# A change to a kernel

A Trainium2 kernel in raw Bass. Each change is traced through the code before it is run; then its result is given, and at the end why.

## The inputs

From the reference program:

~~~python
kernel_name = 'mk_perceiver_d1_seqx_r2_0635d6'
~~~

The reference program's inputs, by name, type and shape:

~~~text
x: float32 [32, 32, 1024]
ctx_512: float32 [32, 257, 256]
L0_xattn_Wq: float32 [1024, 1024]
L0_xattn_Wkv_expand: float32 [2048, 256]
L0_xattn_Wout: float32 [1024, 1024]
L0_attn_nu_log: float32 [128]
L0_attn_theta_log: float32 [128]
L0_attn_B_re: float32 [128, 1024]
L0_attn_B_im: float32 [128, 1024]
L0_attn_C_re: float32 [1024, 128]
L0_attn_C_im: float32 [1024, 128]
L0_attn_D: float32 [1024]
L0_ffn_in_gamma: float32 [1024]
L0_ffn_in_beta: float32 [1024]
L0_ffn_agg_w: float32 [1024, 1024]
L0_ffn_agg_b: float32 [1024]
L0_ffn_pn_gamma: float32 [1024]
L0_ffn_pn_beta: float32 [1024]
L0_ffn_d1_w: float32 [1024, 4096]
L0_ffn_d1_b: float32 [4096]
L0_ffn_d2_w: float32 [4096, 1024]
L0_ffn_d2_b: float32 [1024]
L0_ffn_bc_w: float32 [1024, 1024]
L0_ffn_bc_b: float32 [1024]
L0_ffn_gate_w: float32 [1024, 1024]
L0_ffn_gate_b: float32 [1024]
L0_ffn_out_gamma: float32 [1024]
L0_ffn_out_beta: float32 [1024]
~~~

## The kernel

This version passes the check below. Parts that the changes do not touch are left out, as marked.

~~~python
from contextlib import ExitStack
import concourse.bass as bass
from concourse import mybir
F32 = mybir.dt.float32
I32 = mybir.dt.int32
ALU = mybir.AluOpType
ACT = mybir.ActivationFunctionType
AX = mybir.AxisListType
P = 128
BANK = 512
TWO_PI = 6.283185307179586
MASKED = -1.0e38
LN_EPS = 1e-5
FFN_EPS = 1e-6
class Count:
    def __init__(self, sem):
        self.sem, self.n, self.term = sem, 0, 0
    def one(self, instruction, by=1):
        instruction.then_inc(self.sem, by)
        self.n += by
        return self.term + self.n
    def enter(self, turn, per_turn):
        self.start, self.per_turn, self.term = self.n, per_turn, turn * per_turn
    def leave(self, turns):
        assert self.n - self.start == self.per_turn, (self.n - self.start, self.per_turn)
        self.n, self.term = self.start + turns * self.per_turn, 0
def build(nc, x, ctx_512, Wq, Wkv, Wout, nu_log, theta_log, B_re, B_im, C_re, C_im, Dskip,
          in_gamma, in_beta, agg_w, agg_b, pn_gamma, pn_beta, d1_w, d1_b, d2_w, d2_b,
          bc_w, bc_b, gate_w, gate_b, out_gamma, out_beta, out):
    NB, SQ, D = x.shape
    L = ctx_512.shape[2]
    HEADS = 16
    HD = D // HEADS
    KD, KL = D // P, L // P
    BT = P // SQ
    G = NB // BT
    NST = nu_log.shape[0]
    HID = d1_w.shape[1]
    NJ = 4
    W4 = D // NJ
    H4 = HID // NJ
    STEPS = 4
    assert SQ == 32 and P == NST and L == 2 * P and W4 == 256 and H4 == 2 * BANK
    x_t = x.rearrange("b s d -> (b s) d").rearrange("(g p) d -> g p d", p=P)
    out_t = out.rearrange("b s d -> (b s) d").rearrange("(g p) d -> g p d", p=P)
    wo_t = Wout.rearrange("(g p) d -> g p d", p=P)
    with ExitStack() as ctx:
        mem = ctx.enter_context(nc.sbuf_tensor("mem", [P, 53200], F32))
        ps = ctx.enter_context(nc.psum_tensor("ps", [P, 8 * BANK], F32))
        top = [0]
        def take(cols, at=None):
            lo = top[0] if at is None else at
            if at is None:
                top[0] += cols
            assert lo + cols <= 53200, lo + cols
            return mem[:, lo:lo + cols]
        def shaped(ap, **dims):
            return ap.rearrange("p (" + " ".join(dims) + ") -> p " + " ".join(dims), **dims)
        R_WQ = 0
        R_WKV = KD * D
        R_O = R_WKV + KL * 2 * D
        R_WO = R_O + G * D
        R_BC = R_WO + KD * D
        R_T = R_BC + 4 * D
        wqT = shaped(take(KD * D, R_WQ), k=KD, n=D)
        wkvT = shaped(take(KL * 2 * D, R_WKV), k=KL, n=2 * D)
        o_all = shaped(take(G * D, R_O), g=G, n=D)
        woT = shaped(take(KD * D, R_WO), k=KD, n=D)
        bT = shaped(take(2 * D, R_BC), c=2, k=KD, n=NST)
        cT = shaped(take(2 * D, R_BC + 2 * D), c=2, n=D)
        gw = shaped(take(KD * D, R_WO), k=KD, n=D)
        raw = [take(D, R_T + i * D) for i in range(4)]
        qT = shaped(take(D, R_T + 4 * D), c=KD, t=P)
        kT = shaped(take(D, R_T + 5 * D), c=KD, t=P)
        v = take(D, R_T + 6 * D)
        ctx_in = take(L, R_T + 7 * D)
        ctxT = shaped(take(L, R_T + 7 * D + L), k=KL, t=P)
        raw_bc = take(4 * P, R_T + 7 * D + 2 * L)
        top[0] = R_T + 8 * D
        R_U = top[0]
        x_in = take(D)
        xn = take(D)
        xnT = shaped(take(D), k=KD, t=P)
        raw_wo = take(D)
        scores = shaped(take(HEADS * SQ), h=HEADS, k=SQ)
        probs = take(HEADS * SQ)
        probsT = shaped(take(HEADS * P), h=HEADS, q=P)
        o_st = take(D, R_T)
        oT = shaped(take(D, R_T + D), k=KD, t=P)
        xd = take(D, R_U + D)
        x2 = take(D, R_U + 2 * D)
        xd_last = take(D, R_U + 3 * D)
        x1 = take(D, R_U + 4 * D)
        x1n = take(D, R_U + 5 * D)
        x1nT = shaped(take(D, R_U + 6 * D), k=KD, t=P)
        top[0] = R_U + 7 * D
        R_STATE = top[0]
        state = [shaped(take(2 * BT * 48), c=2, b=BT, t=48) for _ in range(2)]
        stmp = shaped(take(2 * P), c=2, b=BT, t=SQ)
        R_H = top[0]
        hT = shaped(take(2 * P), c=2, b=BT, t=SQ)
        R_SKIP = top[0]
        dskip = take(D)
        zst = take(D, R_U)
        zT = shaped(take(D, R_U + D), k=KD, t=P)
        hid = take(H4, R_T)
        hidT = shaped(take(H4, R_T + D), c=H4 // P, m=P)
        th = take(W4, R_U + 4 * D)
        thb = take(W4, R_U + 4 * D + W4)
        tn = take(W4, R_U + 4 * D + 2 * W4)
        bcast = shaped(take(D, R_U + 5 * D), j=NJ, n=W4)
        gate_out = take(D, R_U + 5 * D)
        gate_bias = take(D, R_U + 6 * D)
        d1_bias = take(H4, R_SKIP)
        spread = shaped(take(G * P, R_STATE), g=G, t=P)
        tT = shaped(take(2 * P, R_H), c=2, m=P)
        back = shaped(take(G * 2 * D, R_WQ), t=G, w=2 * D)
        x_back, gate_back = back[:, :, 0:D], back[:, :, D:2 * D]
        t_z = [take(D, R_WO + i * D) for i in range(6)] + [take(D, R_O + (4 + i) * D) for i in range(2)]
        t_gamma = take(D, R_WO + 6 * D)
        t_beta = take(D, R_WO + 7 * D)
        packed_names = ["in_g", "in_b", "agg_b", "pn_g", "pn_b", "d2_b", "bc_b"]
        packed = {n: take(W4) for n in packed_names}
        ident = take(P)
        same_row = take(P)
        causal = take(SQ)
        group_mask = take(NJ)
        small = take(176)
        mvz = shaped(take(2 * G), g=G, c=2)
        zscale = take(G)
        zshift = take(G)
        SLOT = 2 * D
        ring = [take(SLOT, R_T + (1 + i) * SLOT) for i in range(3)] + [take(SLOT, R_WKV + SLOT)]
        resident = [take(SLOT, R_WQ + i * SLOT) for i in range(4)] + [take(SLOT, R_WKV), take(SLOT, R_U + 2 * D)] \
            + [take(SLOT, R_O + i * SLOT) for i in range(4)] + [take(SLOT, R_BC + i * SLOT) for i in range(2)]
        RING, RES = len(ring), len(resident)
        EARLY = 5
        D1P = 2 * KD
        D2P = HID // P // 2
        PIECES = D1P + D2P
# ... lines 141 to 154 left out
        s6f = small[:, 101:107]
        s24 = shaped(small[:, 107:131], j=NJ, c=6)
        ssmk = small[:, 131:133]
        powers8 = small[:, 133:141]
# ... lines 159 to 163 left out
        x2_d = nc.dram_tensor("x2_spill", [G, P, D], F32, kind="Internal").ap()
        gate_d = nc.dram_tensor("gate_spill", [G, P, D], F32, kind="Internal").ap()
        def bank(i, cols=BANK):
            return ps[:, i * BANK:i * BANK + cols]
        TA, TB = bank(0), bank(1)
        def sem(name):
            return ctx.enter_context(nc.semaphore(name))
# ... lines 171 to 176 left out
        dve_chain = sem("dve_chain")
        act_chain = sem("act_chain")
        pool_chain = sem("pool_chain")
        raw_in = [sem(f"raw_in{i}") for i in range(4)]
        x_loaded = sem("x_loaded")
        ctx_loaded = sem("ctx_loaded")
        wo_loaded = sem("wo_loaded")
# ... lines 184 to 186 left out
        b_full, b_free = sem("b_full"), sem("b_free")
# ... lines 188 to 196 left out
        pT_ready = sem("pT_ready")
        ost_ready = sem("ost_ready")
        y_full, y_read = sem("y_full"), sem("y_read")
        x1_ready = sem("x1_ready")
        x1n_ready = sem("x1n_ready")
        xd_ready = sem("xd_ready")
        bu_full, bu_evac = sem("bu_full"), sem("bu_evac")
        h_ready = sem("h_ready")
        c_full, c_read = sem("c_full"), sem("c_read")
        par_loaded = sem("par_loaded")
        gbias_loaded = sem("gbias_loaded")
# ... lines 208 to 210 left out
        res_in = sem("res_in")
        zv_ready, zr_ready = sem("zv_ready"), sem("zr_ready")
        st_in, st_full = sem("st_in"), sem("st_full")
        tn_ready = sem("tn_ready")
# ... lines 215 to 217 left out
        hsum_ready, hid_ready = sem("hsum_ready"), sem("hid_ready")
        g_full, g_read = sem("g_full"), sem("g_read")
        sig_ready = sem("sig_ready")
        x2_stored = sem("x2_stored")
        res_late = sem("res_late")
        th_loaded, zx_loaded = sem("th_loaded"), sem("zx_loaded")
        gate_stored = sem("gate_stored")
        back_in = [sem(f"back_in{i}") for i in range(2)]
        norm_arg, normed, scaled, skip_ready = sem("norm_arg"), sem("normed"), sem("scaled"), sem("skip_ready")
        bc_ready = sem("bc_ready")
        tail_in = sem("tail_in")
        bb_full, bb_read = sem("bb_full"), sem("bb_read")
        tz_ready = sem("tz_ready")
        fin_ready = sem("fin_ready")
        xd_half, bzero, tsum_ready = sem("xd_half"), sem("bzero"), sem("tsum_ready")
        zshift_ready, tz_used = sem("zshift_ready"), sem("tz_used")
        passed_dve, passed_pool, passed_pe = sem("passed_dve"), sem("passed_pool"), sem("passed_pe")
        out_done = sem("out_done")
        z_added, centred = sem("z_added"), sem("centred")
        block = ctx.enter_context(nc.Block())
        NA0 = NB0 = KD + 4
        PER_TILE = 3
        NB1 = NB0 + PER_TILE * G
        N_RING = PIECES - RES
        RESIDENT_Q = [1, 4, 7, 10, 12, 15, 18, 20, 23, 26, 28, 31]
        BC_DONE = 2 * (KD // 2) + STEPS * N_RING
        NB2 = NB1 + 2 * G
        AGG = KD // 2
        chunk_of = [(j, c) for j in range(NJ) for c in range(2)]
        def piece_source(q):
            if q < D1P:
                i, k = divmod(q, KD)
                return d1_w[k * P:(k + 1) * P, :].rearrange("p (j n) -> p j n", j=NJ)[:, :, i * BANK:(i + 1) * BANK]
            c, jp = divmod(q - D1P, 2)
            return d2_w.rearrange("(j c p) n -> p c j n", j=NJ, c=H4 // P)[:, c, 2 * jp:2 * jp + 2, :]
        def as_piece(slot, q):
            return shaped(slot, j=NJ, n=BANK) if q < D1P else shaped(slot, j=2, n=D)
        @block.sync
        def _(sp):
            def load_ctx(g):
                for j in range(BT):
                    sp.dma_start(ctx_in[32 * j:32 * j + SQ, :], ctx_512[g * BT + j, 0:SQ, :])\
                      .then_inc(ctx_loaded, 16)
            def load_prep(g):
                sp.dma_start(raw_wo, wo_t[g, :, :]).then_inc(wo_loaded, 16)
                for n, w in enumerate((C_re, C_im)):
                    sp.dma_start(raw_bc[:, n * P:(n + 1) * P], w[bass.ts(g, P), :]).then_inc(bc_loaded, 16)
                for n, w in enumerate((B_re, B_im)):
                    sp.dma_start(raw_bc[:, (2 + n) * P:(3 + n) * P], w[:, bass.ts(g, P)])\
                      .then_inc(bc_loaded, 16)
            sp.dma_start(x_in, x_t[0, :, :]).then_inc(x_loaded, 16)
            for n in range(KD + 4):
                s = n % 4
# ... lines 271 to 278 left out
                      .then_inc(raw_in[s], 16)
                if n == 3:
                    load_ctx(0)
            load_prep(0)
            sp.wait_ge(xn_ready, 1)
            sp.dma_start(x_in, x_t[1, :, :]).then_inc(x_loaded, 16)
            sp.dma_start(dskip, Dskip[None, :].broadcast_to([P, D])).then_inc(dskip_loaded, 16)
            def next_tile(it):
                sp.wait_ge(a_free, NA0 + PER_TILE * it + PER_TILE)
                sp.wait_ge(b_free, NB0 + PER_TILE * it + PER_TILE)
                load_ctx(it + 1)
                load_prep(it + 1)
                sp.wait_ge(xn_ready, it + 2)
            with sp.Fori(0, G - 2) as it:
                next_tile(it)
                sp.dma_start(x_in, x_t[it + 2, :, :]).then_inc(x_loaded, 16)
            next_tile(G - 2)
            sp.dma_start(x_in, x_t[0, :, :]).then_inc(x_loaded, 16)
            for name, w in (("in_g", in_gamma), ("in_b", in_beta), ("agg_b", agg_b), ("pn_g", pn_gamma),
                            ("pn_b", pn_beta), ("d2_b", d2_b), ("bc_b", bc_b)):
                for j in range(NJ):
                    sp.dma_start(packed[name][32 * j:32 * j + 32, :],
                                 w[None, j * W4:(j + 1) * W4].broadcast_to([32, W4])).then_inc(par_loaded, 16)
            bc_v = bc_w.rearrange("(n j p) d -> n p j d", j=2, p=P)
            def store_x2(g):
                sp.wait_ge(c_read, 2 * g + 3)
                sp.dma_start(x2_d[g, :, :], x2).then_inc(x2_stored, 16)
            sp.wait_ge(y_read, 2)
            sp.dma_start(x_in, x_t[1, :, :]).then_inc(x_loaded, 16)
            with sp.Fori(2, G) as g:
                sp.wait_ge(y_read, 2 * g)
                sp.dma_start(x_in, x_t[g, :, :]).then_inc(x_loaded, 16)
                store_x2(g - 2)
            store_x2(G - 2)
            sp.wait_ge(ost_ready, G)
            def load_resident(r):
                sp.dma_start(as_piece(resident[r], RESIDENT_Q[r]), piece_source(RESIDENT_Q[r])).then_inc(res_late, 16)
            load_resident(EARLY + 1)
            load_resident(EARLY + 2)
            sp.wait_ge(y_full, 2 * G)
            sp.dma_start(gw, gate_w.rearrange("(k p) n -> p k n", p=P)).then_inc(gw_loaded, 16)
            load_resident(EARLY + 3)
            store_x2(G - 1)
            load_resident(EARLY + 4)
            sp.wait_ge(x2_stored, 16 * G)
            last = x2_d.rearrange("g (b s) d -> (g b) s d", s=SQ)
            for j in range(NJ):
                sp.dma_start(th[32 * j:32 * j + 32, :], last[:, SQ - 1, j * W4:(j + 1) * W4])\
                  .then_inc(th_loaded, 16)
            sp.wait_ge(xd_ready, G)
            sp.dma_start(gate_bias, gate_b[None, :].broadcast_to([P, D])).then_inc(gbias_loaded, 16)
            for j in range(NJ):
                sp.dma_start(d1_bias[32 * j:32 * j + 32, :],
                             d1_b[None, j * H4:(j + 1) * H4].broadcast_to([32, H4])).then_inc(gbias_loaded, 16)
            sp.wait_ge(zv_ready, 1)
            for r in (EARLY, RES - 2, RES - 1):
                load_resident(r)
            with sp.Fori(0, STEPS) as step:
                m = 0
                for q in range(PIECES):
                    if q in RESIDENT_Q:
                        continue
                    s = (AGG + m) % RING
                    sp.wait_ge(slot_used, N_RING * step + AGG + m - RING + 1)
                    sp.dma_start(as_piece(ring[s], q), piece_source(q)).then_inc(slot_in[s], 16)
                    m += 1
            for n in range(AGG):
                m = AGG + STEPS * N_RING + n
                sp.wait_ge(slot_used, m - RING + 1)
                sp.dma_start(shaped(ring[m % RING], j=2, n=D), bc_v[n, :, :, :]).then_inc(slot_in[m % RING], 16)
            sp.wait_ge(g_read, 2 * G + 2)
            sp.dma_start(t_gamma, out_gamma[None, :].broadcast_to([P, D])).then_inc(tail_in, 16)
            sp.dma_start(t_beta, out_beta[None, :].broadcast_to([P, D])).then_inc(tail_in, 16)
            sp.wait_ge(gate_stored, 16 * (G + 1))
# ... lines 353 to 365 left out
        def _(pool):
            chain = Count(pool_chain)
            def then(instruction):
                pool.wait_ge(pool_chain, chain.one(instruction))
            def ones_where_zero(ap, base, pattern):
                return nc.gpsimd.affine_select(out=ap, in_=ap, compare_op=ALU.not_equal, fill=1.0, base=base,
                                               pattern=pattern, channel_multiplier=1)
# ... lines 373 to 376 left out
            then(nc.gpsimd.memset(half, 0.5))
            quad = shaped(probsT[:, 0, :], j=BT, k=SQ)
            then(nc.gpsimd.memset(quad, 0.0))
            then(nc.gpsimd.affine_select(out=quad, in_=quad, compare_op=ALU.is_ge, fill=MASKED, base=0,
                                         pattern=[[-SQ, BT], [-1, SQ]], channel_multiplier=1))
            for j in range(BT):
                then(nc.gpsimd.tensor_copy(causal[32 * j:32 * j + 32, :], quad[32 * j:32 * j + 32, j, :]))
            then(nc.gpsimd.memset(probsT, 0.0))
# ... lines 385 to 387 left out
            def power_of(dst, src, exponent):
                return nc.gpsimd.tensor_tensor(dst, src, exponent, ALU.pow)
            pool.wait_ge(var_ready, 1)
            power_of(rstd, veps, power).then_inc(rstd_ready, 1)
            pool.wait_ge(const_ready, 1)
            for j in range(NJ):
                then(nc.gpsimd.memset(group_mask[32 * j:32 * j + 32, j:j + 1], 1.0))
            then(nc.gpsimd.memset(same_row, 0.0))
            for m in range(1 - NJ, NJ - 1):
                then(ones_where_zero(same_row, 32 * m, [[-1, P]]))
            ones_where_zero(same_row, 32 * (NJ - 1), [[-1, P]]).then_inc(const_ready, 1)
            pool.wait_ge(ssm_pool, 1)
            power_of(gam, ssm[:, 12:13], half).then_inc(gam_ready, 1)
            with pool.Fori(1, G) as g:
                pool.wait_ge(var_ready, g + 1)
                power_of(rstd, veps, power).then_inc(rstd_ready, 1)
            def load_o(g):
                nc.gpsimd.tensor_copy(o_st, o_all[:, g, :]).then_inc(ost_ready, 1)
            def residual(g, xd=xd):
                pool.wait_ge(var_ready, G + g + 1)
                power_of(rstd, veps, power).then_inc(rstd_ready, 1)
                if xd is not xd_last:
                    pool.wait_ge(c_read, 2 * g + 1)
                pool.wait_ge(x1n_ready, g + 1)
                nc.gpsimd.tensor_tensor(xd, x1n, dskip, ALU.mult).then_inc(xd_half, 1)
                pool.wait_ge(xd_half, g + 1)
                nc.gpsimd.tensor_tensor(xd, xd, x1, ALU.add).then_inc(xd_ready, 1)
            pool.wait_ge(dskip_loaded, 16)
            pool.wait_ge(o_evac, 2)
# ... lines 417 to 425 left out
            residual(G - 1, xd_last)
            pool.wait_ge(zv_ready, 1)
            power_of(zscale, vz, powers8).then_inc(zr_ready, 1)
            pool.wait_ge(c_full, 2 * G)
# ... lines 430 to 442 left out
            def skipped(t):
                pool.wait_ge(tz_ready, t + 1)
                nc.gpsimd.tensor_tensor(x_back[:, t, :], x_back[:, t, :], t_beta, ALU.add).then_inc(skip_ready, 1)
# ... lines 446 to 456 left out
        def _(act):
            A = Count(a_free)
            qk, vv = Count(qk_evac), Count(v_evac)
            def copy(dst, src):
                return nc.scalar.activation(dst, src, ACT.Copy)
            def bank_a(dst, src=None):
                act.wait_ge(a_full, A.term + A.n + 1)
                A.one(copy(dst, shaped(TA, k=4, n=P) if src is None else src))
# ... lines 465 to 481 left out
            def transposed(g):
                bank_a(xnT[:, 0:4, :])
                bank_a(ctxT, shaped(TA[:, 0:L], k=KL, n=P))
            def projected(g):
                for dst in (qT, kT):
                    for f in range(2):
                        act.wait_ge(qk_full, qk.term + qk.n + 1)
                        qk.one(copy(dst[:, 4 * f:4 * f + 4, :], shaped(bank(2 + f), c=4, t=P)))
                    if dst is qT:
                        bank_a(woT[:, 4:8, bass.ts(g, P)])
                for n in range(2):
                    act.wait_ge(v_full, vv.term + vv.n + 1)
                    vv.one(copy(v[:, n * BANK:(n + 1) * BANK], bank(4 + n)))
            def exponentials(g):
                act.wait_ge(shifted_ready, g + 1)
                nc.scalar.activation(probs, scores.rearrange("p h k -> p (h k)"), ACT.Exp,
                                     scale=float(HD) ** -0.5).then_inc(exp_ready, 1)
# ... lines 499 to 504 left out
            transposed(1)
            with act.Fori(0, G - 2) as it:
                A.enter(it, PER_TILE), qk.enter(it, 4), vv.enter(it, 2)
                exponentials(it)
# ... lines 509 to 512 left out
            projected(G - 1)
            for r in range(EARLY):
                act.dma_start(as_piece(resident[r], RESIDENT_Q[r]), piece_source(RESIDENT_Q[r])).then_inc(res_in, 16)
            agg_v = agg_w.rearrange("(n j p) d -> n p j d", j=2, p=P)
            for m in (3, 0):
# ... lines 518 to 523 left out
            def bu(g):
                act.wait_ge(bu_full, g + 1)
                for c in range(2):
                    last = nc.scalar.activation(state[0][:, c, :, 16:16 + SQ],
                                                shaped(bank(6)[:, c * P:(c + 1) * P], b=BT, t=SQ),
                                                ACT.Copy, scale=gam)
                last.then_inc(bu_evac, 1)
            act.wait_ge(gam_ready, 1)
            act.sem_inc(bu_evac, 1)
            bank_a(oT[:, 0:4, :])
            with act.Fori(1, G - 1) as g:
                A.enter(g - 1, 2)
                bank_a(x1nT[:, 0:4, :])
# ... lines 537 to 544 left out
            def z_tile(dst, src, t):
                at = slice(t, t + 1) if isinstance(t, int) else bass.ds(t, 1)
                return nc.scalar.activation(dst, src, ACT.Identity, scale=zscale[:, at], bias=zshift[:, at])
            def z_load(t, transposed_before):
                act.wait_ge(b_full, transposed_before)
                act.dma_start(zst, x2_d[t, :, :]).then_inc(zx_loaded, 16)
            def z_norm(t):
                act.wait_ge(zx_loaded, 16 * t + 16)
                z_tile(zst, zst, t).then_inc(z_ready, 1)
            def gate_store(t):
                act.wait_ge(g_read, 2 * t + 4)
                act.dma_start(gate_d[t, :, :], gate_out).then_inc(gate_stored, 16)
            def before_hidden(step):
                bank_a(zT[:, 0:4, :])
                z_load(2 * step + 1, NB2 + 3 * step + 1)
                bank_a(tT, shaped(TA[:, 0:2 * P], c=2, m=P))
                z_norm(2 * step + 1)
                bank_a(zT[:, 0:4, :])
                gate_store(2 * step)
            def hidden(step, more):
                if more:
                    z_load(2 * step + 2, NB2 + 3 * step + 2)
                for i in range(2):
                    act.wait_ge(hsum_ready, 2 * step + i + 1)
                    part = hid[:, i * BANK:(i + 1) * BANK]
                    nc.scalar.activation(part, part, ACT.Gelu).then_inc(hid_ready, 1)
                bank_a(hidT[:, 0:4, :])
                if more:
                    z_norm(2 * step + 2)
                gate_store(2 * step + 1)
            act.wait_ge(x2_stored, 16 * G)
            z_load(0, NB2)
            act.wait_ge(zshift_ready, 1)
            z_norm(0)
            bank_a(tT, shaped(TA[:, 0:2 * P], c=2, m=P))
            before_hidden(0)
            with act.Fori(0, STEPS - 1) as step:
                A.enter(step, 4)
                hidden(step, True)
                before_hidden(step + 1)
                A.leave(STEPS - 1)
            hidden(STEPS - 1, False)
            bank_a(tT, shaped(TA[:, 0:2 * P], c=2, m=P))
            def sigmoid_and_z(t):
                act.wait_ge(back_in[t % 2], 32 * (t // 2 + 1))
                nc.scalar.activation(gate_back[:, t, :], gate_back[:, t, :], ACT.Sigmoid).then_inc(sig_ready, 1)
                z_tile(t_z[t], x_back[:, t, :], t).then_inc(tz_ready, 1)
            act.wait_ge(g_read, 2 * G + 2)
            for t in range(G):
                sigmoid_and_z(t)
        @block.vector
        def _(dve):
            chain = Count(dve_chain)
            B = Count(b_free)
            def then(instruction):
                dve.wait_ge(dve_chain, chain.one(instruction))
            def bank_b(dst, src=None):
                dve.wait_ge(b_full, B.term + B.n + 1)
                B.one(nc.vector.tensor_copy(dst, shaped(TB, k=4, n=P) if src is None else src))
            def settled():
                dve.sem_inc(passed_dve, 1)
            def moments(src, eps):
                for i in range(2):
                    ins = nc.vector.bn_stats(s6[:, i, :], src[:, i * BANK:(i + 1) * BANK])
                    chain.one(ins) if i == 0 else then(ins)
                settled()
                then(nc.vector.bn_aggr(mv, s6))
                nc.vector.tensor_scalar_add(veps, mv[:, 1:2], eps).then_inc(var_ready, 1)
            def norm(dst, src, n):
                dve.wait_ge(rstd_ready, n + 1)
                return nc.vector.tensor_scalar(dst, src, mv[:, 0:1], rstd, ALU.subtract, ALU.mult)
            def layer_norm(g):
                dve.wait_ge(x_loaded, 16 * g + 16)
                moments(x_in, LN_EPS)
                norm(xn, x_in, g).then_inc(xn_ready, 1)
            layer_norm(0)
            col = [ssm[:, i:i + 1] for i in range(20)]
# ... lines 622 to 666 left out
            def prepared_o(g):
                bank_b(woT[:, 0:4, bass.ts(g, P)])
            def prepared_bc(g):
                dve.wait_ge(b_full, B.term + B.n + 1)
                nc.vector.tensor_copy(cT[:, 0, bass.ts(g, P)], TB[:, 0:P])
                nc.vector.tensor_scalar_mul(cT[:, 1, bass.ts(g, P)], TB[:, P:2 * P], -1.0)
                B.one(nc.vector.tensor_copy(bT[:, :, g, :], shaped(TB[:, 2 * P:4 * P], c=2, n=P)))
            def softmax(g):
                dve.wait_ge(s_full, g + 1)
                mask = causal[:, None, :].broadcast_to([P, HEADS // 2, SQ])
                for e in range(2):
                    ins = tt(scores[:, e::2, :], shaped(bank(6 + e)[:, 0:BANK // 2], h=HEADS // 2, k=SQ), mask, ALU.add)
                    chain.one(ins) if e == 0 else ins.then_inc(s_read, 1)
                dve.wait_ge(s_read, g + 2)
                then(nc.vector.reduce_max(mx, scores, axis=AX.X))
                tt(scores, scores, mx[:, :, None].broadcast_to([P, HEADS, SQ]), ALU.subtract)\
                    .then_inc(shifted_ready, 1)
                dve.wait_ge(exp_ready, g + 1)
                then(nc.vector.reduce_sum(rs, shaped(probs, h=HEADS, k=SQ), axis=AX.X))
                then(nc.vector.reciprocal(ri, rs))
                for j in range(BT):
                    r = slice(32 * j, 32 * j + 32)
                    last = nc.vector.transpose(probsT[r, :, 32 * j:32 * j + SQ], probs[r, :])
                last.then_inc(pT_ready, 1)
            def attention_out(g):
                for n in range(2):
                    dve.wait_ge(o_full, 2 * g + n + 1)
                    tt(o_all[:, g, n * BANK:(n + 1) * BANK], bank(4 + n), ri[:, 8 * n:8 * n + 8, None].broadcast_to([P, 8, HD]), ALU.mult)\
                        .then_inc(o_evac, 1)
# ... lines 696 to 702 left out
            dve.sem_inc(s_read, 1)
            def attend(it, more):
                bank_b(xnT[:, 4:8, :])
                softmax(it)
                prepared_o(it + 1)
                if more:
                    layer_norm(it + 2)
                attention_out(it)
                prepared_bc(it + 1)
            with dve.Fori(0, G - 2) as it:
                B.enter(it, PER_TILE), chain.enter(it, 7)
                attend(it, True)
                B.leave(G - 2), chain.leave(G - 2)
            attend(G - 2, False)
            bank_b(oT[:, 4:8, :])
            softmax(G - 1)
            def residual(g, n, meanwhile=None):
                h = slice(n * BANK, (n + 1) * BANK)
                if n == 0:
                    dve.wait_ge(x_loaded, 16 * g + 16 * (G + 1))
                dve.wait_ge(y_full, 2 * g + n + 1)
                tt(x1[:, h], x_in[:, h], bank(2 + n), ALU.add).then_inc(y_read, 1)
                dve.wait_ge(y_read, 2 * g + n + 1)
                settled()
                ins = nc.vector.bn_stats(s6[:, n, :], x1[:, h])
                if n == 0:
                    chain.one(ins)
                    return
                then(ins)
                settled()
                then(nc.vector.bn_aggr(mv, s6))
                nc.vector.tensor_scalar_add(veps, mv[:, 1:2], LN_EPS).then_inc(var_ready, 1)
                if meanwhile:
                    meanwhile()
                norm(x1n, x1, G + g).then_inc(x1n_ready, 1)
            def recurrence(g, before=()):
                dve.wait_ge(bu_evac, g + 2)
                for l in range(5):
                    if l in before:
                        before[l]()
                    s, src, dst = 2 ** l, state[l % 2], state[(l + 1) % 2]
                    a, b, nb = (apow[:, l, i:i + 1] for i in range(3))
                    now, old = slice(16, 16 + SQ), slice(16 - s, 16 - s + SQ)
                    to = dst[:, :, :, now] if l < 4 else hT
                    then(stt(stmp.rearrange("p c b t -> p (c b) t"),
                             src.rearrange("p c b t -> p (c b) t")[:, :, old], a,
                             src.rearrange("p c b t -> p (c b) t")[:, :, now], ALU.mult, ALU.add))
                    chain.one(stt(to[:, 0], src[:, 1, :, old], nb, stmp[:, 0], ALU.mult, ALU.add))
                    ins = stt(to[:, 1], src[:, 0, :, old], b, stmp[:, 1], ALU.mult, ALU.add)
                    then(ins) if l < 4 else ins.then_inc(h_ready, 1)
            def add_states(g, first, more, xd=xd, at=4):
                dve.wait_ge(xd_ready, g + 1)
                if not first:
                    dve.wait_ge(x2_stored, 16 * g)
                for n in range(2):
                    h = slice(n * BANK, (n + 1) * BANK)
                    dve.wait_ge(c_full, 2 * g + n + 1)
                    tt(x2[:, h], xd[:, h], bank(at + n), ALU.add).then_inc(c_read, 1)
                if more:
                    bank_b(oT[:, 4:8, :])
                dve.wait_ge(c_read, 2 * g + 3)
                settled()
                for i in range(2):
                    ins = nc.vector.bn_stats(s6x[:, i, :], x2[:, i * BANK:(i + 1) * BANK])
                    chain.one(ins) if i == 0 else then(ins)
                settled()
                then(nc.vector.bn_aggr(mvx, s6x))
                chain.one(nc.vector.tensor_copy(mvz[:, g, :], mvx))
            dve.sem_inc(c_read, 1)
            residual(0, 0)
            attention_out(G - 1)
            residual(0, 1, lambda: bank_b(oT[:, 4:8, :]))
            def turn(g, first, more):
                bank_b(x1nT[:, 4:8, :])
                dve.wait_ge(xd_ready, g)
                residual(g, 0)
                recurrence(g - 1)
                residual(g, 1)
                add_states(g - 1, first, more)
            turn(1, True, True)
            with dve.Fori(2, G - 1) as g:
                B.enter(g - 2, 2), chain.enter(g - 2, 21)
                turn(g, False, True)
                B.leave(G - 3), chain.leave(G - 3)
            bank_b(x1nT[:, 4:8, :])
            dve.wait_ge(xd_ready, G - 1)
            residual(G - 1, 0)
            residual(G - 1, 1)
            recurrence(G - 2, {1: lambda: bank_b(x1nT[:, 4:8, :])})
            recurrence(G - 1, {4: lambda: dve.wait_ge(c_full, 2 * G - 2)})
            add_states(G - 2, False, False)
            add_states(G - 1, False, False, xd_last, 2)
            dve.wait_ge(dve_chain, chain.n)
            ts(vz, mvz[:, :, 1], LN_EPS, None, ALU.add).then_inc(zv_ready, 1)
            dve.wait_ge(zr_ready, 1)
            then(tt(zshift, mvz[:, :, 0], zscale, ALU.mult))
            ts(zshift, zshift, -1.0, None, ALU.mult).then_inc(zshift_ready, 1)
            st_n, p_n = Count(st_in), Count(p_read)
            def packed_norm(dst, src, eps, n, meanwhile=None):
                then(nc.vector.bn_stats(s6f, src))
                st_n.one(tt(s24, s6f[:, None, :].broadcast_to([P, NJ, 6]),
                            group_mask[:, :, None].broadcast_to([P, NJ, 6]), ALU.mult))
                if meanwhile:
                    meanwhile()
                dve.wait_ge(st_full, st_n.term + st_n.n)
                settled()
                then(nc.vector.bn_aggr(mv, bank(7)[:, 0:24]))
                nc.vector.tensor_scalar_add(veps, mv[:, 1:2], eps).then_inc(var_ready, 1)
                then(norm(dst, src, n))
            dve.wait_ge(par_loaded, 16 * 7 * NJ)
            dve.wait_ge(th_loaded, 16 * NJ)
            dve.wait_ge(const_ready, 2)
            packed_norm(tn, th, LN_EPS, 2 * G)
            packed_norm(thb, tn, FFN_EPS, 2 * G + 1)
            then(tt(thb, thb, packed["in_g"], ALU.mult))
            tt(tn, thb, packed["in_b"], ALU.add).then_inc(tn_ready, 1)
            dve.wait_ge(slot_used, AGG)
            then(tt(th, bank(6)[:, 0:W4], packed["agg_b"], ALU.add))
            dve.wait_ge(gbias_loaded, 16 * (1 + NJ))
            dve.sem_inc(g_read, 2)
            dve.sem_inc(gate_stored, 16)
            def gate_sum(t, n):
                h = slice(n * BANK, (n + 1) * BANK)
                dve.wait_ge(g_full, 2 * t + n + 1)
                if n == 0:
                    dve.wait_ge(gate_stored, 16 * t + 16)
                tt(gate_out[:, h], bank(4 + n), gate_bias[:, h], ALU.add).then_inc(g_read, 1)
            def hidden_sum(step, i):
                h = slice(i * BANK, (i + 1) * BANK)
                dve.wait_ge(hp_full, 2 * step + i + 1)
                tt(hid[:, h], bank(2 + i), d1_bias[:, h], ALU.add).then_inc(hsum_ready, 1)
            with dve.Fori(0, STEPS) as step:
                B.enter(step, 3), chain.enter(step, 6), st_n.enter(step, 1)
                packed_norm(tn, th, FFN_EPS, step + 2 * G + 2, lambda: bank_b(zT[:, 4:8, :]))
                then(tt(tn, tn, packed["pn_g"], ALU.mult))
                tt(tn, tn, packed["pn_b"], ALU.add).then_inc(tn_ready, 1)
                then(tt(thb, th, packed["d2_b"], ALU.add))
                gate_sum(2 * step, 0)
                hidden_sum(step, 0)
# ... lines 842 to 847 left out
                dve.wait_ge(p_full, step + 1)
                then(tt(th, bank(6)[:, 0:W4], thb, ALU.add))
                B.leave(STEPS), chain.leave(STEPS), st_n.leave(STEPS)
            nc.vector.tensor_copy(tn, th).then_inc(tn_ready, 1)
            dve.wait_ge(slot_used, BC_DONE)
            dve.wait_ge(bzero, 1)
            for j in range(NJ):
                r = slice(32 * j, 32 * j + 32)
                last = tt(bcast[r, j, :], bank(6)[r, 0:W4], packed["bc_b"][r, :], ALU.add)
            last.then_inc(bc_ready, 1)
            def gated(t):
                dve.wait_ge(sig_ready, t + 1)
                for n in range(2):
                    h = slice(n * BANK, (n + 1) * BANK)
                    dve.wait_ge(bb_full, 2 * t + n + 1)
                    tt(gate_back[:, t, h], bank(2 + 2 * (t % 2) + n), gate_back[:, t, h], ALU.mult).then_inc(bb_read, 1)
            def finish(t):
                dve.wait_ge(rstd_ready, t + (2 * G + STEPS + 3))
                dve.wait_ge(skip_ready, t + 1)
                dve.wait_ge(centred, t + 1)
                stt(x_back[:, t, :], gate_back[:, t, :], t_rstd[t % 2], x_back[:, t, :], ALU.mult, ALU.add)\
                    .then_inc(fin_ready, 1)
# ... lines 870 to 895 left out
        def _(pe):
            A, B = Count(a_full), Count(b_full)
            def four(fulls, free, dst, blocks):
                if not (isinstance(fulls.term, int) and fulls.term + fulls.n == 0):
                    pe.wait_ge(free, fulls.term + fulls.n)
                for i, b in enumerate(blocks):
                    last = nc.tensor.transpose(dst[:, i * P:(i + 1) * P], b, ident)
                fulls.one(last)
            def bank_a(*blocks):
                four(A, a_free, TA, blocks)
            def bank_b(*blocks):
                four(B, b_free, TB, blocks)
            def cols(ap, *ks):
                return [ap[:, k * P:(k + 1) * P] for k in ks]
            def product(dst, lhsTs, rhss):
                for k, (l, r) in enumerate(zip(lhsTs, rhss)):
                    last = nc.tensor.matmul(dst, l, r, start=(k == 0), stop=(k == len(lhsTs) - 1))
                return last
# ... lines 914 to 925 left out
            def transposes(g):
                pe.wait_ge(xn_ready, g + 1)
                bank_a(*cols(xn, 0, 1, 2, 3))
                bank_b(*cols(xn, 4, 5, 6, 7))
                pe.wait_ge(ctx_loaded, 16 * BT * g + 16 * BT)
                bank_a(*cols(ctx_in, 0, 1))
            def prepare_bc(g):
                pe.wait_ge(bc_loaded, 64 * g + 64)
                bank_b(*cols(raw_bc, 0, 1, 2, 3))
            def heads_product(f, w, acts, ks):
                for c in range(4 * f, 4 * f + 4):
                    last = product(bank(2 + f)[:, (c % 4) * P:(c % 4 + 1) * P],
                                   [w[:, k, c * P:(c + 1) * P] for k in range(ks)],
                                   [acts[:, k, :] for k in range(ks)])
                last.then_inc(qk_full, 1)
            def queries(g, first):
                pe.wait_ge(a_free, A.term + A.n)
                pe.wait_ge(b_free, B.term + B.n)
                for f in range(2):
                    if not first:
                        pe.wait_ge(qk_evac, 4 * g - 1 + f)
                    heads_product(f, wqT, xnT, KD)
                    if f == 0:
                        pe.wait_ge(wo_loaded, 16 * g + 16)
                        bank_b(*cols(raw_wo, 0, 1, 2, 3))
                bank_a(*cols(raw_wo, 4, 5, 6, 7))
            def keys(g):
                for f in range(2):
                    pe.wait_ge(qk_evac, 4 * g + f + 1)
                    heads_product(f, wkvT, ctxT, KL)
            def values(g, first):
                for n in range(2):
                    if not first:
                        pe.wait_ge(o_evac, 2 * g - 1 + n)
                    product(bank(4 + n), [ctxT[:, k, :] for k in range(KL)],
                            [wkvT[:, k, D + n * BANK:D + (n + 1) * BANK] for k in range(KL)]).then_inc(v_full, 1)
            def score(g):
                pe.wait_ge(qk_evac, 4 * g + 4)
                pe.wait_ge(s_read, g + 1)
                pe.sem_inc(passed_pe, 1)
                for c in range(KD):
                    for e in range(2):
                        for j in range(BT):
                            r, t = slice(64 * e, 64 * e + HD), slice(32 * j, 32 * j + SQ)
                            last = nc.tensor.matmul(bank(6 + e)[t, c * SQ:(c + 1) * SQ], qT[r, c, t], kT[r, c, t],
                                                    start=True, stop=True)
                last.then_inc(s_full, 1)
            def weighted(g):
                pe.wait_ge(pT_ready, g + 1)
                pe.wait_ge(v_evac, 2 * g + 2)
                for n in range(2):
                    for h in range(8 * n, 8 * n + 8):
                        last = nc.tensor.matmul(bank(4 + n)[:, (h % 8) * HD:(h % 8 + 1) * HD], probsT[:, h, :],
                                                v[:, h * HD:(h + 1) * HD], start=True, stop=True)
                    last.then_inc(o_full, 1)
            transposes(0)
            queries(0, True)
# ... lines 983 to 995 left out
            def load_o(g):
                pe.wait_ge(ost_ready, g + 1)
                bank_a(*cols(o_st, 0, 1, 2, 3))
                bank_b(*cols(o_st, 4, 5, 6, 7))
            def project(g, n, first=False):
                if not first:
                    pe.wait_ge(y_read, 2 * g - 1 + n)
                product(bank(2 + n), [oT[:, k, :] for k in range(KD)],
                        [woT[:, k, n * BANK:(n + 1) * BANK] for k in range(KD)]).then_inc(y_full, 1)
            def transpose_x1n(g):
                pe.wait_ge(x1n_ready, g + 1)
                bank_a(*cols(x1n, 0, 1, 2, 3))
                bank_b(*cols(x1n, 4, 5, 6, 7))
            def inputs(g):
                pe.wait_ge(bu_evac, g + 1)
                pe.wait_ge(a_free, A.term + A.n)
                pe.wait_ge(b_free, B.term + B.n)
                for c in range(2):
                    last = product(bank(6)[:, c * P:(c + 1) * P], [bT[:, c, k, :] for k in range(KD)],
                                   [x1nT[:, k, :] for k in range(KD)])
                last.then_inc(bu_full, 1)
            def outputs(g, first, at=4):
                pe.wait_ge(h_ready, g + 1)
                for n in range(2):
                    if not first:
                        pe.wait_ge(c_read, 2 * g + n)
                    product(bank(at + n), [hT[:, c].rearrange("p b t -> p (b t)") for c in range(2)],
                            [cT[:, c, n * BANK:(n + 1) * BANK] for c in range(2)]).then_inc(c_full, 1)
# ... lines 1024 to 1039 left out
            def turn(g):
                transpose_x1n(g - 1)
                project(g, 0)
                inputs(g - 1)
                project(g, 1)
                outputs(g - 1, False)
                load_o(g + 1)
# ... lines 1047 to 1056 left out
            outputs(G - 2, False)
            pe.wait_ge(y_read, 2 * G)
            outputs(G - 1, True, 2)
            pe.wait_ge(const_ready, 2)
            fills = [Count(s) for s in slot_in]
            used = Count(slot_used)
            def stats(n):
                pe.wait_ge(st_in, n)
                nc.tensor.matmul(bank(7)[:, 0:24], same_row, small[:, 107:131], start=True, stop=True)\
                    .then_inc(st_full, 1)
            def transposed_thought(n):
                pe.wait_ge(tn_ready, n)
                bank_a(*cols(tn, 0, 1))
            def streamed(s):
                fills[s].n += 16
                pe.wait_ge(slot_in[s], fills[s].term + fills[s].n)
# ... lines 1073 to 1089 left out
            rows_product(0)
            pe.wait_ge(res_in, 16 * EARLY)
            pe.wait_ge(gw_loaded, 16)
            def z_transposes(t):
                pe.wait_ge(z_ready, t + 1)
                bank_a(*cols(zst, 0, 1, 2, 3))
                bank_b(*cols(zst, 4, 5, 6, 7))
            def gate_product(t, u):
                n, k = divmod(u, KD)
                if k == 0:
                    pe.wait_ge(g_read, 2 * t + n + 1)
                last = nc.tensor.matmul(bank(4 + n), zT[:, k, :], gw[:, k, n * BANK:(n + 1) * BANK],
                                        start=(k == 0), stop=(k == KD - 1))
                if k == KD - 1:
                    last.then_inc(g_full, 1)
            def gates(t, lo, hi):
                for u in range(lo, hi):
                    gate_product(t, u)
            def next_piece(q, m):
                if q in RESIDENT_Q:
                    return as_piece(resident[RESIDENT_Q.index(q)], q), m
                streamed((AGG + m) % RING)
                return as_piece(ring[(AGG + m) % RING], q), m + 1
            with pe.Fori(0, STEPS) as step:
# ... lines 1114 to 1125 left out
                for q in range(D1P):
                    i, k = divmod(q, KD)
                    if q == RESIDENT_Q[EARLY]:
                        pe.wait_ge(res_late, 16 * (RES - EARLY))
                    piece, m = next_piece(q, m)
                    for j in range(NJ):
# ... lines 1132 to 1134 left out
                    if k == KD - 1:
                        last.then_inc(hp_full, 1)
                    else:
                        used.one(last) if q not in RESIDENT_Q else None
# ... lines 1139 to 1155 left out
                for q in range(D1P, PIECES):
# ... lines 1157 to 1167 left out
                    if q == PIECES - 1:
                        last.then_inc(p_full, 1)
                    elif q not in RESIDENT_Q:
                        used.one(last)
# ... lines 1172 to 1188 left out
_INS = ["x", "ctx_512", "L0_xattn_Wq", "L0_xattn_Wkv_expand", "L0_xattn_Wout", "L0_attn_nu_log",
# ... lines 1190 to 1193 left out
def kernel(**inputs):
# ... lines 1195 to 1200 left out
    for name in _INS:
        a = _np.ascontiguousarray(inputs[name])
        arrays[f"in_{name}_dram"] = a
        args.append(nc.dram_tensor(f"in_{name}_dram", a.shape, _mybir.dt.from_np(a.dtype), kind="ExternalInput").ap())
    shape = inputs["x"].shape
    args.append(nc.dram_tensor("out_0_dram", shape, _mybir.dt.float32, kind="ExternalOutput").ap())
# ... lines 1207 to 1210 left out
~~~

## The check

Each version is built for the chip and then run in the instruction-level simulator with its race detector on. The run must end, and the outputs must be finite and agree with the reference within bounds. A version can fail by a data race, a semaphore race, a deadlock, NaN or inf, wrong values, a read of memory that it has not written, or a refusal by the build. The simulator fills memory that was never written with NaN and refuses most reads of bytes that still belong to an earlier tile.

## Change 1, to the kernel above

~~~diff
--- before.py
+++ after.py
@@ -90,6 +90,7 @@
         xd = take(D, R_U + D)
         x2 = take(D, R_U + 2 * D)
         xd_last = take(D, R_U + 3 * D)
+        x2_last = x_in
         x1 = take(D, R_U + 4 * D)
         x1n = take(D, R_U + 5 * D)
         x1nT = shaped(take(D, R_U + 6 * D), k=KD, t=P)
@@ -239,7 +240,7 @@
         PER_TILE = 3
         NB1 = NB0 + PER_TILE * G
         N_RING = PIECES - RES
-        RESIDENT_Q = [1, 4, 7, 10, 12, 15, 18, 20, 23, 26, 28, 31]
+        RESIDENT_Q = [1, 4, 7, 10, 12, 15, 18, 20, 22, 24, 28, 31]
         BC_DONE = 2 * (KD // 2) + STEPS * N_RING
         NB2 = NB1 + 2 * G
         AGG = KD // 2
@@ -300,32 +301,41 @@
                     sp.dma_start(packed[name][32 * j:32 * j + 32, :],
                                  w[None, j * W4:(j + 1) * W4].broadcast_to([32, W4])).then_inc(par_loaded, 16)
             bc_v = bc_w.rearrange("(n j p) d -> n p j d", j=2, p=P)
-            def store_x2(g):
+            def store_x2(g, x2=x2):
                 sp.wait_ge(c_read, 2 * g + 3)
                 sp.dma_start(x2_d[g, :, :], x2).then_inc(x2_stored, 16)
-            sp.wait_ge(y_read, 2)
-            sp.dma_start(x_in, x_t[1, :, :]).then_inc(x_loaded, 16)
-            with sp.Fori(2, G) as g:
+            def next_x(g):
                 sp.wait_ge(y_read, 2 * g)
                 sp.dma_start(x_in, x_t[g, :, :]).then_inc(x_loaded, 16)
-                store_x2(g - 2)
-            store_x2(G - 2)
-            sp.wait_ge(ost_ready, G)
             def load_resident(r):
                 sp.dma_start(as_piece(resident[r], RESIDENT_Q[r]), piece_source(RESIDENT_Q[r])).then_inc(res_late, 16)
-            load_resident(EARLY + 1)
-            load_resident(EARLY + 2)
+            next_x(1)
+            d2_v = d2_w.rearrange("(j c p) n -> p c j n", j=NJ, c=H4 // P)
+            with sp.Fori(1, G // 2) as i:
+                next_x(2 * i)
+                store_x2(2 * i - 2)
+                next_x(2 * i + 1)
+                store_x2(2 * i - 1)
+                sp.wait_ge(ost_ready, 2 * i)
+                sp.dma_start(shaped(mem[:, bass.ds(i * SLOT + (R_O - SLOT), SLOT)], j=2, n=D),
+                             d2_v[:, bass.ds(i, 1), 0:2, :].rearrange("p c j n -> p (c j) n")).then_inc(res_late, 16)
+            sp.wait_ge(ost_ready, G)
+            load_resident(EARLY + 4)
             sp.wait_ge(y_full, 2 * G)
             sp.dma_start(gw, gate_w.rearrange("(k p) n -> p k n", p=P)).then_inc(gw_loaded, 16)
-            load_resident(EARLY + 3)
-            store_x2(G - 1)
-            load_resident(EARLY + 4)
-            sp.wait_ge(x2_stored, 16 * G)
+            store_x2(G - 2)
             last = x2_d.rearrange("g (b s) d -> (g b) s d", s=SQ)
+            old = NB - BT
+            sp.wait_ge(xd_ready, G)
+            sp.wait_ge(x2_stored, 16 * (G - 1))
             for j in range(NJ):
-                sp.dma_start(th[32 * j:32 * j + 32, :], last[:, SQ - 1, j * W4:(j + 1) * W4])\
+                sp.dma_start(th[32 * j:32 * j + old, :], last[0:old, SQ - 1, j * W4:(j + 1) * W4])\
                   .then_inc(th_loaded, 16)
-            sp.wait_ge(xd_ready, G)
+            sp.wait_ge(c_read, 2 * G + 1)
+            for j in range(NJ):
+                sp.dma_start(th[32 * j + old:32 * j + 32, :], x2_last[SQ - 1::SQ, j * W4:(j + 1) * W4])\
+                  .then_inc(th_loaded, 16)
+            store_x2(G - 1, x2_last)
             sp.dma_start(gate_bias, gate_b[None, :].broadcast_to([P, D])).then_inc(gbias_loaded, 16)
             for j in range(NJ):
                 sp.dma_start(d1_bias[32 * j:32 * j + 32, :],
@@ -750,9 +760,9 @@
                     chain.one(stt(to[:, 0], src[:, 1, :, old], nb, stmp[:, 0], ALU.mult, ALU.add))
                     ins = stt(to[:, 1], src[:, 0, :, old], b, stmp[:, 1], ALU.mult, ALU.add)
                     then(ins) if l < 4 else ins.then_inc(h_ready, 1)
-            def add_states(g, first, more, xd=xd, at=4):
+            def add_states(g, first, more, xd=xd, at=4, x2=x2):
                 dve.wait_ge(xd_ready, g + 1)
-                if not first:
+                if not first and x2 is not x2_last:
                     dve.wait_ge(x2_stored, 16 * g)
                 for n in range(2):
                     h = slice(n * BANK, (n + 1) * BANK)
@@ -791,7 +801,7 @@
             recurrence(G - 2, {1: lambda: bank_b(x1nT[:, 4:8, :])})
             recurrence(G - 1, {4: lambda: dve.wait_ge(c_full, 2 * G - 2)})
             add_states(G - 2, False, False)
-            add_states(G - 1, False, False, xd_last, 2)
+            add_states(G - 1, False, False, xd_last, 2, x2_last)
             dve.wait_ge(dve_chain, chain.n)
             ts(vz, mvz[:, :, 1], LN_EPS, None, ALU.add).then_inc(zv_ready, 1)
             dve.wait_ge(zr_ready, 1)
@@ -810,7 +820,7 @@
                 nc.vector.tensor_scalar_add(veps, mv[:, 1:2], eps).then_inc(var_ready, 1)
                 then(norm(dst, src, n))
             dve.wait_ge(par_loaded, 16 * 7 * NJ)
-            dve.wait_ge(th_loaded, 16 * NJ)
+            dve.wait_ge(th_loaded, 32 * NJ)
             dve.wait_ge(const_ready, 2)
             packed_norm(tn, th, LN_EPS, 2 * G)
             packed_norm(thb, tn, FFN_EPS, 2 * G + 1)
~~~

### Trace

**Step 1. The diff in order.**
Constants follow from the asserts: W4=256 gives D=1024, KD=8, SLOT=2048, H4=1024, HID=4096. D1P=D2P=16, PIECES=32, RES=12. Eight `t_z` tiles and STEPS=4 at two tiles a step give G=8, NB=32, BT=4.
- `x2_last = x_in`: the last tile's sum goes to R_U instead of `x2` (R_U+2D).
- `RESIDENT_Q`: entries 8 and 9 become 22 and 24 (were 23 and 26).
- The sync loop is unrolled by two. Residents 6 to 8 load inside it at a register offset, after `ost_ready`.
- Resident 9, `gw` and `store_x2(G - 2)` are reordered, and the wait for `x2_stored` drops from 16G to 16(G-1).
- `th` loads in two parts: rows 0:28 from DRAM and four rows from `x2_last`.
- `store_x2(G-1, x2_last)` moves after them.
- `add_states` takes `x2` and skips the `x2_stored` wait for `x2_last`.
- `th_loaded` goes from 64 to 128.

**Step 2. Resident list.**
Do the dropped completion increments still match? `if k == KD - 1: last.then_inc(hp_full, 1)` skips `used` for q=7 and 15, and q=31 skips it too. All three remain resident, so N_RING=20 holds and `slot_used` totals stay. `RESIDENT_Q[EARLY]` is still 15, below D1P, so the PE wait on `res_late` still occurs.

**Step 3. Loop loads.**
For i=1,2,3 the address is R_O+(i-1)·2048, which is `resident[6..8]`. The source is c=i, j 0:2, which is q=18,20,22, matching the list. Entry 9 is q=24, c=4, jp=0, in `load_resident(EARLY + 4)`.
`res_late` receives 3+1+3=7 increments of 16, or 112, and PE waits for `16 * (RES - EARLY)`=112.
Slot i-1 covers `o_all` tiles 2i-2 and 2i-1. `sp.wait_ge(ost_ready, 2 * i)` means Pool has copied tiles 0 to 2i-1. i=1 frees tiles 0,1; i=3 frees 4,5; the final wait for 8 frees 6,7. The bytes are free in time.
The grouping `(c j)` with c of size 1 cannot be judged from the printed builder code. Register slices such as `bass.ts(g, P)` and `bass.ds(t, 1)` already occur.

**Step 4. Can the sync queue block itself?**
The old loop ran next_x(g), store(g-2) for g=2..7. The new one runs g=2i, 2i+1 for i=1..3, the same sequence. At i=1 the waits are y_read 4, c_read 3, y_read 6, c_read 5, ost_ready 2; at i=3 they are 12, 11, 14, 13, 6. c_read 4i+1 comes after `project(2i)`, which needed `ost_ready` 2i+1, so the added wait is already met.
After the loop, stores 0 to 5 are issued. `add_states(6)` waits for x2_stored 96, which those provide. `y_full` 16 needs x tile 7, loaded at i=3. `store_x2(6)` waits for c_read 15 = 1+14. The last tile's c_read is 17, which both `2 * G + 1` and `2 * g + 3` request. There is no cycle.

**Step 5. `th` contents and place.**
`th` sits at R_U+4D, inside `x1`. Pool's last read of `x1` precedes `xd_ready` 8, and `sp.wait_ge(xd_ready, G)` stands before the loads. Rows 0:28 are tiles 0 to 6, already stored by x2_stored 112. `x2_last[SQ-1::SQ]` gives partitions 31, 63, 95, 127: four rows for `32j+28:32j+32`. Eight DMAs give 128, which is what the DVE waits for. The partition step is in dim 0 of a DMA, where the SBUF rule about later dims does not bite. Values are right.

**Step 6. Removed wait before reusing `x2`.**
`resident[5]` overwrites R_U+2D to R_U+4D. `store_x2(6)` has ended by x2_stored 112, and sync waits for `zv_ready` before that load. `dve.wait_ge(dve_chain, chain.n)` places the bn_stats of `x2` before `zv_ready`. `gate_bias` over `x1nT` follows c_read 17, behind all readers. This reuse closes.

**Step 7. First write to `x2_last`.**
The DVE reads `x_in` in `residual(G - 1, 1)` and waits for y_read 16 there, ahead of `add_states(G - 1)`. The last x load was awaited through `x_loaded`. The write is ordered.

**Step 8. Who writes R_U next?**
`zst = take(D, R_U)` names the same 1024 columns as `x_in`, now `x2_last`. The scalar engine's code is:
`act.wait_ge(x2_stored, 16 * G)`, then `z_load(0, NB2)`, which waits for `b_full` NB2 and issues `act.dma_start(zst, x2_d[t, :, :])`.
Readers of `x2_last` are the final store, the four `th` DMAs and two bn_stats on the DVE.
- The store is covered by x2_stored 128.
- The `th` DMAs signal only `th_loaded`, which ACT does not wait for. They are issued before the store on the same queue. The Trainium skill's DMA page says that within one queue of one engine a later descriptor's completion guarantees earlier ones have finished reading. Four partitions use k=4 engines, the lowest numbered, and the 128-partition store uses all 16. This may hold on the chip; whether the detector credits it is not shown.
- The bn_stats remain: `dve.wait_ge(c_read, 2 * g + 3)` (17), then `nc.vector.bn_stats(s6x[:, i, :], x2[:, i * BANK:(i + 1) * BANK])` twice.

**Step 9. Does any wait put those bn_stats before the z_load?**
Sync is released by c_read 17, the very value that releases the bn_stats. From there it issues four `th` DMAs and the store with no further DVE wait. x2_stored reaches 128 from that store alone. `b_full` NB2 counts PE transposes up to x1n tile 7, which precede these bn_stats and depend on none of them. The DVE signals their end through `dve_chain` and `zv_ready`; ACT's related wait, `zshift_ready`, stands after `z_load(0, NB2)`.
Before the change the bn_stats read R_U+2D while z_load wrote R_U, so no wait was needed. Now the read and the DMA write share R_U..R_U+1024 unordered. The DMA's latency probably makes values come out right, but time is not an order.
ACT lines 537 to 544 are left out; they lie earlier in its stream, and the printed lines show no wait for these bn_stats.

**Step 10. Forecast.**
Counts, resident addresses and values close. The fault met first is the unordered pair in `add_states(G - 1)` and `z_load(0, NB2)`: a DVE read of `x2_last` against a DMA write of `zst`. The `th` DMA reads against the same write are a second, weaker candidate. A data race is expected.

Verdict before the run: it fails with a data race (chance of passing: 12 in 100).

### Result

The version failed with a data race.

~~~text
RaceCondition: Single-core race (core 0)
WRITE(mem) without proper synchronization with prior op READ(mem) which is DVE instruction #472, but this WRITE is only synchronized with DVE instructions through #471. The current op is SDMA packets on HWDGE queue of Activation (qActDynamicHW) engines 0,1,2,3,4,5,6,7,8,9,10,11,12,13,14,15 (#11 on engine 0).
Prior Instruction I-1734 : DVE BNStats out=[dt.float32@mem_set+52676:[[53200, 128], [1, 6]]] in=[dt.float32@mem_set+40960:[[53200, 128], [1, 512]]]  update:S[dve_chain]++1
Current Instruction I-895 : ACT DMACopy wait:S[b_full]>=52 out=[dt.float32@mem_set+40960:[[53200, 128], [1, 1024]]] in=[dt.float32@x2_spill_set:[[1024, 128], [1, 1024]]] queue=qActDynamicHW mode=Copy oob_is_err=True cce_op=AluOpType.bypass single_packet=False ant_dge_precooked=True  update:S[zx_loaded]+=16
~~~

## Trying a fix

Step 9 already found this fault: DVE #472, `BNStats` over 512 columns at 40960, is unordered before ACT's `zst` write of 1024 columns there, despite `b_full` 52. ACT must wait for `zv_ready`, signalled behind those reads; waiting for `th_loaded` also closes step 8's weaker candidate directly.

~~~diff
--- before.py
+++ after.py
@@ -584,4 +584,6 @@
                 gate_store(2 * step + 1)
             act.wait_ge(x2_stored, 16 * G)
+            act.wait_ge(th_loaded, 32 * NJ)
+            act.wait_ge(zv_ready, 1)
             z_load(0, NB2)
             act.wait_ge(zshift_ready, 1)
~~~

`zv_ready` follows `dve.wait_ge(dve_chain, chain.n)`, so both reads of `x2_last` end before the load into `zst`. `th_loaded` reaches 128 from eight DMAs issued before the final store. Neither signal needs `z_load(0, NB2)`, so no cycle appears, and no count or space total changes. The remaining risk is a second fault hidden by the first, perhaps from the moved resident loads or left-out tail lines. A pass is expected. Chance of passing: 84 in 100.

The patched version passed the check.

The run confirms that the patched order passes; the patched version was not run on a chip. The `zv_ready` wait cures the fault. The `th_loaded` wait adds more order than needed. "ACT must wait for `zv_ready`" is too strong: the existing `zshift_ready` wait, moved ahead of `z_load(0, NB2)`, orders the reads too. Given up is the overlap of that load with the end of the DVE's statistics.

## Why change 1 failed

The rule is that a write needs an order after each earlier reader's completion, not after the data was produced or copied. `c_read` 17 releases both the DVE's `bn_stats` and the sync queue's copies and store, so `x2_stored` 128 says nothing of the statistics. Before the change `x2` lay at R_U+2D, clear of `zst`.

On a chip the pair is just as unordered, since engines synchronise only through semaphores. The store and load latency, about 2 µs each by the Trainium skill's DMA page, probably lets the short reads finish first; not run.

The trace in hindsight. Step 9 decided it: ACT's waits stop short of the statistics, and `zshift_ready` comes after the load.

Step 4 has one false clause: "`y_full` 16 needs x tile 7". `project(7, 1)` waits for `y_read` 2·7-1+1 = 14, which tile 6 completes; tile 7 gives 15 and 16. The absence of a cycle stands.

Step 8's second candidate, the `th` reads of `x2_last`, is already ordered by the store. With k=4 on the lowest engines, each of those reads comes before the later store's write in its ring, and ACT waits for that store. The patched version's `th_loaded` wait only makes this explicit.

Step 3's `(c j)` grouping was left open; the version with change 1 built and ran to the race, and the patched version passed with it.

To carry over. When a buffer is moved onto columns that another engine's DMA later fills, list every reader of the moved data and find, for each, an order that covers its completion, such as a wait or an explicit drain on the issuing engine. A semaphore raised when the data was produced, or a copy of it stored, does not by itself cover another reader; it does so only where that reader is ordered before it, as the `th` reads are by the store's ring.
